# A change to a kernel

A Trainium2 kernel in raw Bass. Each change is traced through the code before it is run; then its result is given, and at the end why.

## The kernel

This version passes the check below. Parts that the changes do not touch are left out, as marked.

~~~python
from contextlib import ExitStack
import concourse.bass as bass
from concourse import mybir
ALU = mybir.AluOpType
ACT = mybir.ActivationFunctionType
AX_X = mybir.AxisListType.X
AX_XY = mybir.AxisListType.XY
F32 = mybir.dt.float32
F32R = mybir.dt.float32r
BF16 = mybir.dt.bfloat16
P = 128
EPS_RMS = 1e-6
EPS_LN = 1e-5
MASKED = -1e30
RINGS = {"bank": 8, "split": 1, "chain": 1, "max": 1, "summed": 1}
FIRST = 24
USES = {
    "stat": {"chain": 2}, "rms": {"chain": 3}, "norm": {}, "turn": {"bank": 1, "split": 1},
    "q0": {"bank": 1}, "k0": {"bank": 1}, "v0": {"bank": 1}, "ctx": {"bank": 1, "split": 1},
    "qs0": {"bank": 1, "max": 1, "summed": 1, "chain": 1}, "ln": {"chain": 2}, "mt": {"bank": 1},
    "tr0": {"bank": 1}, "pv0": {"bank": 1, "split": 1}, "wo": {"bank": 1},
    "ck": {"bank": 1}, "cv": {"bank": 1}, "q1": {"bank": 1}, "k1": {"bank": 1}, "v1": {"bank": 1},
# ... lines 23 to 27 left out
LOOP_ORDER_TEXT = """
# ... lines 29 to 37 left out
ACT_ORDER_TEXT = """
# ... lines 39 to 45 left out
DVE_ORDER_TEXT = """
# ... lines 47 to 54 left out
def step_of(word):
    name, *numbers = word.split(".")
    return (name, *map(int, numbers))
def steps(text):
    order, stages, banks = [], {}, {}
    for word in text.split():
        word, _, taken = word.partition(":")
        step = step_of(word.rstrip("+-"))
        order.append(step)
        stages[step] = {"+": 2, "-": 0}.get(word[-1], 1)
        banks[step] = [int(c) for c in taken]
    return order, stages, banks
def parts_of(text):
    items = []
    for word in text.split():
        word, _, part = word.partition("/")
        items.append((step_of(word), int(part) if part.isdigit() else part))
    return items
LOOP_ORDER, STAGES, BANKS = steps(LOOP_ORDER_TEXT)
ACT_ORDER, DVE_ORDER = parts_of(ACT_ORDER_TEXT), parts_of(DVE_ORDER_TEXT)
def stage_of(step):
    return STAGES[step]
# ... lines 77 to 111 left out
SUMMED = {1: ("qsA", "qsB"), 2: ("qs2",)}
CARRIED_SUMS = [step for step in LOOP_ORDER for k in SUMMED
                if step[0] in SUMMED[k] and (STAGES[step] + 1) % 3 < (STAGES["ln", k] + 1) % 3]
CARRIED = [(p, step) for step in LOOP_ORDER for p in sources(step) if (STAGES[p] + 1) % 3 < (STAGES[step] + 1) % 3]
# ... lines 116 to 121 left out
    for step, _ in ACT_ORDER:
        if step in inside and "split" in USES[step[0]]:
            given["split"].append((step, 0, 0))
    for step, _ in ACT_ORDER:
# ... lines 126 to 142 left out
def slot_uses(order):
    uses = {r: [0] * n for r, n in RINGS.items()}
    for r, given in signals(order).items():
        for _, _, s in given:
            uses[r][s] += 1
    return uses
class Counts:
    def __init__(self, order, before, per_turn, turn, past=None, settle=False, after=()):
        self.past, self.settle = past, settle
        self.after = after
        self.of = {step: {"place": k, **{r: [None] * n for r, n in USES[step[0]].items()}} for k, step in enumerate(order)}
        self.seen = set()
        for ring, given in signals(order).items():
# ... lines 156 to 163 left out
    def next(self, step):
        self.seen.add(step)
        return self.of[step]
    def source(self, step, reader):
        if STAGES[step] == STAGES[reader]:
            return self.of.get(step)
        return self.past.of.get(step) if self.past else None
def wait(eng, sem, value):
    if not (isinstance(value, int) and value < 1):
        eng.wait_ge(sem, value)
def decoder(nc, x, ctx, w, out):
    NB, T, C = x.shape
    S = ctx.shape[1]
    H = 16
    KT = C // P
    TT = T // P
# ... lines 180 to 182 left out
    MF = w["f1"].shape[1] // P
    assert (T, C, S, D0, D1) == (256, 256, 77, 64, 16)
    def part(*stages):
        return [step for step in LOOP_ORDER if stage_of(step) in stages]
# ... lines 187 to 189 left out
    before = {r: [FIRST if r == "bank" else 0] * n for r, n in RINGS.items()}
    turns = []
    for order, count, batch in parts:
        uses = slot_uses(order)
        turns.append((order, before, uses, count, batch))
        before = {r: [a + count * b for a, b in zip(before[r], uses[r])] for r in RINGS}
    with ExitStack() as stack:
        def sb(name, shape, dt=F32):
            return stack.enter_context(nc.sbuf_tensor(name, shape, dt))
        def sem(name):
            return stack.enter_context(nc.semaphore(name))
        ps = stack.enter_context(nc.psum_tensor("ps", [P, 8, 512], F32))
        split_names = ("wq0", "wv0", "mq", "mk", "mv", "mp", "cq", "cv", "cp", "f1")
        wh, wl = {}, {}
# ... lines 204 to 207 left out
        wk0 = sb("wk0", [P, KT, H * D0])
# ... lines 209 to 211 left out
        parted = {n: nc.dram_tensor("parted_" + n, [2, P, M0, C], F32, kind="Internal").ap() for n in ("wo0", "f2")}
        wck = sb("wck", [P, KT, C])
# ... lines 214 to 216 left out
        small = sb("small", [P, 20])
# ... lines 218 to 220 left out
        bias_h, minus_bias = sb("bias_h", [P, MF]), sb("minus_bias", [P, MF])
        qbias = sb("qbias", [P, 2, KT])
        kbias = sb("kbias", [P, 2, KT, 2])
        row = sb("row", [P, 3, C])
        head_of32 = sb("head_of32", [P, H], F32R)
        xin = sb("xin", [P, TT, C])
        cin = sb("cin", [P, C])
        stats = sb("stats", [P, 3, TT, 6])
        mv = sb("mv", [P, 3, TT, 2])
# ... lines 230 to 232 left out
        q0T = sb("q0T", [P, M0, T])
# ... lines 234 to 238 left out
        x1 = sb("x1", [P, TT, C])
# ... lines 240 to 254 left out
        over = sb("over", [P, TT, H])
        rows0 = sb("rows0", [P, 2, 4 * S])
        probs0 = sb("probs0", [P, 4, 512])
        probs1 = sb("probs1", [P, 8, 512])
        hTh, hTl = coTh, coTl
        gain = probs0[:, 0, 0:4 * KT].rearrange("p (g k) -> p g k", k=KT)
        shift = probs0[:, 1, 0:3 * KT].rearrange("p (g k) -> p g k", k=KT)
        bias = probs0[:, 2, 0:6 * KT].rearrange("p (g k) -> p g k", k=KT)
        stage_w = [probs1[:, 4 * i:4 * i + 4, :].rearrange("p a b -> p (a b)") for i in range(2)]
        full = [sem(f"full{i}") for i in range(RINGS["bank"])]
        free = [sem(f"free{i}") for i in range(RINGS["bank"])]
        maxed = sem("maxed")
        hi_done = sem("hi_done")
        logged, m_ready = [sem(f"logged{i}") for i in range(3)], [sem(f"m_ready{i}") for i in range(3)]
        aggregating = sem("aggregating")
        chain = sem("chain")
        x_in, xres_in, c_in = sem("x_in"), sem("xres_in"), sem("c_in")
        x_used, x1_used, c_used = sem("x_used"), sem("x1_used"), sem("c_used")
        stat_ready = [sem(f"stat_ready{i}") for i in range(3)]
        rstd_ready = [sem(f"rstd_ready{i}") for i in range(3)]
        norm_ready = [sem(f"norm_ready{i}") for i in range(3)]
        x1_ready, xr_ready = sem("x1_ready"), sem("xr_ready")
        y_ready, y_stored = sem("y_ready"), sem("y_stored")
        parts_out, summed_up = sem("parts_out"), sem("summed_up")
        tail_in = {"wo": sem("wo_in"), "f2": sem("f2_in")}
        w_in = [sem("w_in0"), sem("w_in1")]
        w_free = [sem("w_free0"), sem("w_free1")]
        w_hi, w_bias = sem("w_hi"), sem("w_bias")
        consts_in, consts_made, consts_ready = sem("consts_in"), sem("consts_made"), sem("consts_ready")
        bias_products, bias_read, setup_step = sem("bias_products"), sem("bias_read"), sem("setup_step")
        def bank(s):
            return ps[:, s, :]
        x_v = x.rearrange("b (t p) c -> b p t c", p=P)
        out_v = out.rearrange("b (t p) c -> b p t c", p=P)
        WEIGHTS = [("wq0", 0, None), ("wv0", None, None), ("f1", 3, 2),
                   ("mq", 1, 0), ("mk", 1, 0), ("mv", 1, 0), ("cq", 2, 1), ("cv", None, None),
                   ("mp", None, None), ("cp", None, None), ("wo0", None, None), ("f2", None, None)]
        BIAS = {"mq": 0, "mk": 1, "mv": 2, "cq": 3}
        def staged(i):
            rows, cols = w[WEIGHTS[i][0]].shape
            return stage_w[i % 2][:, 0:rows // P * cols].rearrange("p (k n) -> p k n", n=cols)
        def hidden_rows(k):
            return (xs if k < 4 else xr)[:, k // 2 % 2, k % 2 * P:(k % 2 + 1) * P]
        def orders(eng, run):
            past = None
            for k, (order, before, uses, count, batch) in enumerate(turns):
                if batch is not None:
                    after = turns[k + 1][0] if k + 1 < len(turns) else ()
                    past = Counts(order, before, None, 0, past, k + 1 < len(turns) and turns[k + 1][4] is None, after)
                    run(order, past, batch)
                else:
                    with eng.Fori(0, NB - 3) as i:
                        earlier = {r: [a - b for a, b in zip(before[r], uses[r])] for r in RINGS}
                        run(order, Counts(order, before, uses, i, Counts(order, earlier, uses, i), False, order),
                            (i + 1, i, i + 2))
                    last = {r: [a + (count - 1) * b for a, b in zip(before[r], uses[r])] for r in RINGS}
                    past = Counts(order, last, None, 0)
        def probs_slot(step, r):
            n = step[0]
            if n == "tr0":
                return probs0[:, 2 * r + step[2] % 2, :]
            return probs1[:, (4 if n == "skB" or n == "sk2" and step[1] == 0 else 0) + r, :]
        def rows_of_four(t, g):
            if t == 0:
                return rows0[:, g % 2, :]
            return q0T[:, 2 * g:2 * g + 2, :].rearrange("p a q -> p (a q)")[:, 0:4 * S]
        def norm_place(k, b, t):
            return (2, b * 2 + t + 1) if k == 1 else (1, b * 4 + 2 * k - 4 + t + 1)
        def split_tile(step):
            if step[0] == "ctx":
                return cTh[:], cTl[:], KT, S
            if step == ("turn", 0):
# ... lines 327 to 329 left out
            if step[0] == "pv":
                return zTh[:, step[2]:step[2] + 1, :], zTl[:, step[2]:step[2] + 1, :], 1, T
            ts = slice(step[2] * P, step[2] * P + P)
            if step[1] == 1:
                return z1Th[:, :, ts], z1Tl[:, :, ts], KT, P
            return zTh[:, :, ts], zTl[:, :, ts], KT, P
        block = stack.enter_context(nc.Block())
        @block.sync
        def _(sp):
            small = [(gain, "gains"), (shift, "shifts"), (bias, "biases"), (bias_h[:], "f1b"), (wk0[:], "wk0"),
                     (wck[:], "ck")]
            for tile, n in small:
                src = w[n]
                if n in ("wk0", "ck"):
                    src = src.rearrange("(k p) n -> p k n", p=P)
                sp.dma_start(tile, src).then_inc(consts_in, 16)
            sp.dma_start(row[:, :, :], w["rows"].unsqueeze(0).to_broadcast([P, 3, C])).then_inc(consts_in, 16)
            for i, (n, _g, _s) in enumerate(WEIGHTS):
                if i >= 2:
                    sp.wait_ge(w_free[i % 2], i // 2)
                    sp.wait_ge(w_bias, i - 1)
                sp.dma_start(staged(i), w[n].rearrange("(k p) n -> p k n", p=P)).then_inc(w_in[i % 2], 16)
            sp.dma_start(xin[:], x_v[0]).then_inc(x_in, 16)
            sp.dma_start(x1[:], x_v[0]).then_inc(xres_in, 16)
            sp.dma_start(cin[0:S, :], ctx[0]).then_inc(c_in, 16)
            def store_parts(n, value):
                i = [m for m, _, _ in WEIGHTS].index(n)
                sp.wait_ge(w_free[i % 2], i // 2 + 1)
                sp.dma_start(parted[n][0], tail_h[:].bitcast(F32)).then_inc(parts_out, 16)
                sp.dma_start(parted[n][1], tail_l[:].bitcast(F32)).then_inc(parts_out, 16)
                sp.wait_ge(parts_out, value)
            store_parts("wo0", 32)
            store_parts("f2", 64)
            def run(order, c, batch):
                for step in order:
                    b, u, n = batch[stage_of(step)], c.next(step), step[0]
                    more = not isinstance(b, int) or b + 1 < NB
                    if step == ("turn", 0) and more:
                        sp.wait_ge(x_used, b + 1)
                        sp.dma_start(xin[:], x_at(x_v, b + 1)).then_inc(x_in, 16)
                    elif n == "ctx" and more:
                        sp.wait_ge(c_used, b + 1)
                        sp.dma_start(cin[0:S, :], context_at(b + 1)).then_inc(c_in, 16)
                    elif n == "proj" and step[1] == 1 and ("proj", 1, 1 - step[2]) in c.seen and more:
                        sp.wait_ge(x1_used, b + 1)
                        sp.dma_start(x1[:], x_at(x_v, b + 1)).then_inc(xres_in, 16)
                    elif n == "f2" and (n, 1 - step[1]) in c.seen:
                        sp.wait_ge(y_ready, b * 2 + 2)
                        sp.dma_start(x_at(out_v, b), y[:]).then_inc(y_stored, 16)
            def x_at(tensor, b):
                if isinstance(b, int):
                    return tensor[b]
                return tensor[bass.ds(b, 1)].rearrange("a p t c -> (a p) t c")
            def context_at(b):
                return ctx[b] if isinstance(b, int) else ctx[bass.ds(b, 1)].rearrange("a s c -> (a s) c")
            orders(sp, run)
            sp.wait_ge(y_stored, 16 * NB + 16)
        @block.gpsimd
        def _(pool):
            nc.gpsimd.memset(ident[:], 0.0).then_inc(consts_made, 1)
            nc.gpsimd.memset(causal[:], 0.0).then_inc(consts_made, 1)
            nc.gpsimd.memset(minus_half[:], -0.5).then_inc(consts_made, 1)
            nc.gpsimd.memset(vc[:], 0.0).then_inc(consts_made, 1)
            nc.gpsimd.memset(v1[:], 0.0).then_inc(consts_made, 1)
            nc.gpsimd.memset(k0bd[:], 0.0).then_inc(consts_made, 1)
            pool.wait_ge(consts_made, 6)
            nc.gpsimd.affine_select(out=ident[:], in_=ident[:], compare_op=ALU.not_equal, fill=1.0, base=0,
                                    pattern=[[-1, P]], channel_multiplier=1).then_inc(consts_made, 1)
            nc.gpsimd.affine_select(out=causal[:], in_=causal[:], compare_op=ALU.is_ge, fill=MASKED, base=0,
                                    pattern=[[-1, P]], channel_multiplier=1).then_inc(consts_made, 1)
            pool.wait_ge(consts_made, 8)
            nc.gpsimd.tensor_copy(identb[:], ident[:]).then_inc(consts_made, 1)
            def inverse_root(stage, ready, ts):
                pool.wait_ge(stat_ready[stage], ready)
                nc.gpsimd.tensor_tensor(rstd[:, stage, ts], veps[:, stage, ts], minus_half[:, ts],
                                        ALU.pow).then_inc(rstd_ready[stage], 1)
            def load_parts(kind):
                n = "wo0" if kind == "wo" else "f2"
                nc.gpsimd.dma_start(tail_h[:], parted[n][0]).then_inc(tail_in[kind], 16)
                nc.gpsimd.dma_start(tail_l[:], parted[n][1]).then_inc(tail_in[kind], 16)
            pool.wait_ge(parts_out, 64)
            load_parts("wo")
            def run(order, c, batch):
                for step in order:
                    b, u, n = batch[stage_of(step)], c.next(step), step[0]
                    if n == "rms":
                        inverse_root(0, b + 1, slice(0, TT))
                    elif n == "stat":
                        k, t = step[1:]
                        inverse_root(*norm_place(k, b, t), slice(t, t + 1))
                    elif n == "norm" and step[1] > 1:
                        k, t = step[1:]
                        if k == 2 and t == 0:
                            pool.wait_ge(y_stored, b * 16 + 16)
                        pool.wait_ge(stat_ready[1], norm_place(k, b, t)[1])
                        nc.gpsimd.tensor_tensor(xr[:, t, :], xs[:, t, :], row[:, k - 1, :], ALU.add).then_inc(xr_ready, 1)
                        if step == ("norm", 2, 1) and ("wo", 0) in order:
                            load_parts("wo")
                    elif n == "norm" and step[1] == 1:
                        t = step[2]
                        pool.wait_ge(norm_ready[2], b * 2 + t + 1)
                        nc.gpsimd.tensor_tensor(x1[:, t, :], x1[:, t, :], row[:, 0, :], ALU.add).then_inc(x1_ready, 1)
                    if n in ("wo", "f2") and (n, 1 - step[1]) in c.seen:
                        done = {s: v for st in order if st[0] == n for s, v, _ in c.of[st]["bank"]}
                        for s, v in done.items():
                            pool.wait_ge(full[s], v)
                        later = [st[0] for st in (order if n == "wo" else ()) if st[0] == "f2"]
                        later += [st[0] for st in c.after if st[0] in ("wo", "f2")]
                        nc.gpsimd.tensor_tensor(passed[:], minus_half[:], minus_half[:], ALU.mult)
                        if later and not (later[0] == "wo" and ("norm", 2, 1) in c.after):
                            load_parts(later[0])
            orders(pool, run)
        @block.scalar
        def _(act):
            def copy(o, i):
                return nc.scalar.copy(o, i)
            def landed(u, j=0):
                s, v, _ = u["bank"][j]
                act.wait_ge(full[s], v)
                return s
            def value_columns(dst, src, s):
                for e in range(2):
                    ins = copy(dst[:, :, 2 * D1 * e:2 * D1 * e + D1],
                               src.rearrange("p (g e d) -> p e g d", e=2, d=D1)[:, e])
                ins.then_inc(free[s], 1)
            def exponential_sums(u, j, w, heads, width, signal=None):
                (s, _, _), (_, _, total) = u["bank"][j], u["max"][j]
                act.wait_ge(maxed, total)
                for i, (t, h) in enumerate(heads):
                    scores = bank(s)[:, i * width:(i + 1) * width]
                    ins = nc.scalar.activation(scores, scores, ACT.Exp, bias=negmax[w][:, t, h:h + 1],
                                               accum_out=sums[w][:, t, h:h + 1])
                ins.then_inc(signal or free[s], 1)
            def summed(c, reader):
                taken = [c.source(st, reader) for st in LOOP_ORDER if st[0] in SUMMED[reader[1]]]
                last = {}
                for of in taken:
                    for s, v, _ in of["bank"] if of else ():
                        last[s] = v
                for s, v in last.items():
                    act.wait_ge(free[s], v)
            def pair_keys(dst, s, width, which):
                for m in range(KT):
                    for e in range(2):
                        ins = nc.scalar.activation(dst[:, m, e, :], bank(s)[:, m * width:(m + 1) * width], ACT.Identity,
                                                   bias=kbias[:, which, m, e:e + 1], scale=parity[:, e:e + 1])
                ins.then_inc(free[s], 1)
            def run(order, c, batch):
                for step, r in ACT_ORDER:
# ... lines 479 to 481 left out
                    if n in ("turn", "ctx", "pv", "pv0"):
                        hi, _, rows, cols = split_tile(step)
                        s = landed(u)
                        copy(hi, bank(s)[:, 0:rows * cols].rearrange("p (a b) -> p a b", b=cols)).then_inc(hi_done, 1)
                    elif n == "q0":
                        s = landed(u)
# ... lines 488 to 496 left out
                    elif n == "v0":
                        s = landed(u)
                        copy(v0[0:S, 512 * step[1]:512 * step[1] + 512], bank(s)[0:S, :]).then_inc(free[s], 1)
                    elif n == "cv":
                        s = landed(u)
# ... lines 502 to 516 left out
                    elif n == "mt":
                        s = landed(u)
                        copy(maxT[:], bank(s)[:, 0:T]).then_inc(free[s], 1)
                    elif n == "tr0":
                        s, (t, g) = landed(u), step[1:]
# ... lines 522 to 530 left out
                    elif n == "q1":
                        s = landed(u)
                        for m in range(KT):
                            ins = nc.scalar.activation(q1T[:, m, :], bank(s)[:, m * T:(m + 1) * T], ACT.Identity,
                                                       bias=qbias[:, step[1] - 1, m:m + 1], scale=float(D1) ** -0.5)
                        ins.then_inc(free[s], 1)
                    elif n == "k1":
                        pair_keys(k1bd, landed(u), T, 0)
                    elif n == "ck":
                        pair_keys(kcbd, landed(u), S, 1)
                if c.settle:
                    for st in CARRIED_SUMS:
                        if st in c.of:
                            for s, v, _ in c.of[st]["bank"]:
                                act.wait_ge(free[s], v)
            act.wait_ge(consts_ready, 1)
            nc.scalar.preload_act_table_set("natural_log_exp_and_others")
            orders(act, run)
        @block.vector
        def _(dve):
            steps = [0]
            def done(ins):
                steps[0] += 1
                ins.then_inc(setup_step, 1)
                dve.wait_ge(setup_step, steps[0])
            dve.wait_ge(consts_in, 16 * 7)
            dve.wait_ge(consts_made, 9)
            evens = ident[:, :].rearrange("p (g e d) -> p e g d", e=2, d=D1)
            for e in range(2):
                done(nc.vector.tensor_reduce(parity[:, e:e + 1], evens[:, e], AX_XY, ALU.add))
            rows_of = ident[:, :].rearrange("p (g a h) -> p h g a", a=2, h=H)
            done(nc.vector.tensor_reduce(z[:, 0, 0:H], rows_of, AX_XY, ALU.add))
            done(nc.vector.tensor_copy(head_of32[:], z[:, 0, 0:H]))
            for i, (n, g, s) in enumerate(WEIGHTS):
                if n == "f2":
                    dve.wait_ge(parts_out, 32)
                dve.wait_ge(w_in[i % 2], 16 * (i // 2 + 1))
                src = staged(i)
                for k in range(src.shape[1]):
                    if g is None:
                        nc.vector.tensor_copy(wh[n][:, k, :], src[:, k, :]).then_inc(w_hi, 1)
                    else:
                        nc.vector.tensor_scalar(wh[n][:, k, :], src[:, k, :], gain[:, g, k:k + 1], None,
                                                ALU.mult).then_inc(w_hi, 1)
                count = sum(w[m].shape[0] // P for m, _, _ in WEIGHTS[:i + 1])
                dve.wait_ge(w_hi, count)
                for k in range(src.shape[1]):
                    scale = 1.0 if g is None else gain[:, g, k:k + 1]
                    ins = nc.vector.scalar_tensor_tensor(out=wl[n][:, k, :], in0=src[:, k, :], scalar=scale,
                                                         in1=wh[n][:, k, :].bitcast(F32), op0=ALU.mult, op1=ALU.subtract)
                ins.then_inc(w_free[i % 2], 1)
                if s is not None:
                    dve.wait_ge(bias_products, sum(1 for m in WEIGHTS[:i + 1] if m[2] is not None))
                    cols = src.shape[2] // P
                    dst = bias_h[:, :] if n == "f1" else bias[:, BIAS[n], :]
                    done(nc.vector.tensor_tensor(dst, ps[:, 0, 0:cols], dst, ALU.add))
                    dve.sem_inc(bias_read, 1)
                if n == "cv":
                    for e, src_bias in enumerate((2, 5)):
                        for k in range(KT):
                            done(nc.vector.tensor_copy(z[:, e, k * P:(k + 1) * P],
                                                       bias[:, src_bias, k:k + 1].to_broadcast([P, P])))
                    for k in range(MF):
                        done(nc.vector.tensor_copy(hidden_rows(k), bias_h[:, k:k + 1].to_broadcast([P, P])))
                    done(nc.vector.tensor_scalar(minus_bias[:], bias_h[:], -1.0, None, ALU.mult))
                    dve.sem_inc(bias_read, 1)
                if n in ("mp", "cp", "f2"):
                    e = ("mp", "cp", "f2").index(n)
                    dve.wait_ge(bias_products, 6 + e)
                    done(nc.vector.tensor_tensor(row[:, e, :], ps[:, 1 + e, 0:C], row[:, e, :], ALU.add))
            for e, i in enumerate((0, 3)):
                done(nc.vector.tensor_scalar(qbias[:, e, :], bias[:, i, :], float(D1) ** -0.5, None, ALU.mult))
            for e, i in enumerate((1, 4)):
                for half in range(2):
                    done(nc.vector.tensor_scalar(kbias[:, e, :, half], bias[:, i, :], parity[:, half:half + 1], None,
                                                 ALU.mult))
            for bank_free in free:
                dve.sem_inc(bank_free, FIRST)
            dve.sem_inc(consts_ready, 3)
            def link(u, j, ins):
                _, v, _ = u["chain"][j]
                ins.then_inc(chain, 1)
                dve.wait_ge(chain, v)
            def statistics(u, src, stage, eps, tiles=range(TT)):
                for t in tiles:
                    ins = nc.vector.bn_stats(stats[:, stage, t, :], src[:, t, :])
                link(u, 0, ins)
                dve.sem_inc(aggregating, 1)
# ... lines 619 to 629 left out
                ins.then_inc(stat_ready[stage], 1)
            def normalise(src, stage, value, dst, tiles=range(TT)):
                dve.wait_ge(rstd_ready[stage], value)
                for t in tiles:
                    if stage == 0:
                        ins = nc.vector.tensor_scalar(dst[:, t, :], src[:, t, :], rstd[:, 0, t:t + 1], None, ALU.mult)
                    else:
                        ins = nc.vector.tensor_scalar(dst[:, t, :], src[:, t, :], mv[:, stage, t, 0:1],
                                                      rstd[:, stage, t:t + 1], ALU.subtract, ALU.mult)
                ins.then_inc(norm_ready[stage], 1)
            def low_part(u, j, hi, lo, a, b, rows=P):
                (s, _, _), (_, _, n) = u["bank"][j], u["split"][j]
                dve.wait_ge(hi_done, n)
                src = bank(s)[0:rows, 0:a * b].rearrange("p (a b) -> p a b", b=b)
                nc.vector.tensor_tensor(lo, src, hi, ALU.subtract).then_inc(free[s], 1)
            def maxima(u, j, dst, heads, width):
                s, v, _ = u["bank"][j]
                dve.wait_ge(full[s], v)
                nc.vector.tensor_reduce(dst, bank(s)[:, 0:heads * width].rearrange("p (h k) -> p h k", h=heads),
                                        AX_X, ALU.max, negate=True).then_inc(maxed, 1)
            def run(order, c, batch):
                for step, r in DVE_ORDER:
# ... lines 652 to 654 left out
                    if n == "rms":
                        dve.wait_ge(x_in, b * 16 + 16)
                        statistics(u, xin, 0, EPS_RMS)
                    elif n == "stat":
# ... lines 659 to 681 left out
                    elif n == "qs0":
# ... lines 683 to 690 left out
                        nc.vector.tensor_tensor(rows_of_four(t, g).rearrange("p (h k) -> p h k", h=4),
                                                bank(s)[:, 0:4 * S].rearrange("p (h k) -> p h k", h=4),
                                                over[:, t, hs].unsqueeze(2).to_broadcast([P, 4, S]),
                                                ALU.mult).then_inc(free[s], 1)
                    elif n == "qs2":
                        maxima(u, r, negmax[1][:, step[1], :].rearrange("p (m r e) -> p r m e", m=KT, e=2)[:, r], 4, S)
# ... lines 697 to 708 left out
                    elif n == "wo":
                        (s, v, _), = u["bank"]
                        t = step[1]
                        dve.wait_ge(full[s], v)
                        dve.wait_ge(xres_in, b * 16 + 16)
                        nc.vector.tensor_tensor(x1[:, t, :], bank(s)[:, 0:C], x1[:, t, :],
                                                ALU.add).then_inc(free[s], 1)
# ... lines 716 to 730 left out
                    elif n == "h":
# ... lines 732 to 747 left out
                        ins.then_inc(free[s], 1)
                    elif n == "f2":
                        (s, v, _), = u["bank"]
                        t = step[1]
                        dve.wait_ge(full[s], v)
                        dve.wait_ge(xr_ready, b * 4 + 3 + t)
                        nc.vector.tensor_tensor(y[:, t, :], bank(s)[:, 0:C], xr[:, t, :],
                                                ALU.add).then_inc(y_ready, 1)
                        dve.wait_ge(y_ready, b * 2 + t + 1)
                        dve.sem_inc(free[s], 1)
            dve.sem_inc(y_stored, 16)
            orders(dve, run)
        @block.tensor
        def _(pe):
            pe.wait_ge(consts_in, 16 * 7)
            products = 0
            for i, (n, g, s) in enumerate(WEIGHTS):
                pe.wait_ge(w_in[i % 2], 16 * (i // 2 + 1))
                src = staged(i)
                if s is not None:
                    if products:
                        pe.wait_ge(bias_read, products)
                    for m in range(src.shape[2] // P):
                        for k in range(KT):
                            ins = pe.matmul(ps[:, 0, m:m + 1], src[:, k, m * P:(m + 1) * P], shift[:, s, k:k + 1],
                                            start=(k == 0), stop=(k == KT - 1))
                    ins.then_inc(bias_products, 1)
                    products += 1
                if n in ("mp", "cp", "f2"):
                    e = ("mp", "cp", "f2").index(n)
                    pe.wait_ge(bias_read, 6)
                    for k in range(src.shape[1]):
                        rows = hidden_rows(k) if n == "f2" else z[:, e, k * P:(k + 1) * P]
                        ins = pe.matmul(ps[:, 1 + e, 0:C], rows, src[:, k, :], start=(k == 0), stop=(k == src.shape[1] - 1))
                    ins.then_inc(bias_products, 1)
                pe.drain().then_inc(w_bias, 1)
            for _ in range(30):
                pe.wait_ge(consts_in, 16 * 7)
            pe.wait_ge(consts_ready, 1)
            for bank_full in full:
                pe.sem_inc(bank_full, FIRST)
            def take_bank(u, j=0):
                s, v, _ = u["bank"][j]
                wait(pe, free[s], v - 1)
                return s
            def landed(c, u, reader):
                last = {}
                found = [(st, c.source(st, reader)) for st in sources(reader)]
                for st, taken in sorted((x for x in found if x[1]), key=lambda x: (STAGES[x[0]] == STAGES[reader], x[1]["place"])):
                    for s, v, _ in taken["bank"]:
                        last[s] = v
                for s, v in last.items():
                    if s not in [x[0] for x in u["bank"][:1]]:
                        pe.wait_ge(free[s], v)
            def three(o, lh, ll, rh, rl, first, last):
                pe.matmul(o, lh, rh, start=first, stop=False)
                pe.matmul(o, lh, rl, start=False, stop=False)
                return pe.matmul(o, ll, rh, start=False, stop=last)
            def turn_tiles(s, src, tiles=range(TT)):
                for k in range(KT):
                    for t in tiles:
                        at = k * len(tiles) + t - tiles[0]
                        ins = pe.transpose(bank(s)[:, at * P:(at + 1) * P],
                                           src[:, t, k * P:(k + 1) * P], ident[:])
                return ins
            def columns_product(u, name, m0, th, tl):
                s = take_bank(u)
                for m in range(2):
                    for k in range(KT):
                        ws = slice((m0 + m) * P, (m0 + m + 1) * P)
                        ins = three(bank(s)[:, m * T:(m + 1) * T], wh[name][:, k, ws], wl[name][:, k, ws],
                                    th[:, k, :], tl[:, k, :], k == 0, k == KT - 1)
                ins.then_inc(full[s], 1)
            def rows_product(u, name, tiles, th, tl):
                s = take_bank(u)
                for i, t in enumerate(tiles):
                    ts = slice(t * P, (t + 1) * P)
                    for k in range(KT):
                        ins = three(bank(s)[:, i * C:(i + 1) * C], th[:, k, ts], tl[:, k, ts],
                                    wh[name][:, k, :], wl[name][:, k, :], k == 0, k == KT - 1)
                ins.then_inc(full[s], 1)
            def tail_product(u, th, tl, t):
                s = take_bank(u)
                ts = slice(t * P, (t + 1) * P)
                for k in range(M0):
                    ins = three(bank(s)[:, 0:C], th[:, k, ts], tl[:, k, ts], tail_h[:, k, :], tail_l[:, k, :],
                                k == 0, k == M0 - 1)
                ins.then_inc(full[s], 1)
            def run(order, c, batch):
                for step in order:
                    b, u, n = batch[stage_of(step)], c.next(step), step[0]
                    if n == "turn":
# ... lines 840 to 844 left out
                        else:
                            t = step[2]
                            place, count = norm_place(g, b, t)
                            pe.wait_ge(norm_ready[place], count)
                            ins = turn_tiles(s, z1 if g == 1 else z, range(t, t + 1))
                        ins.then_inc(full[s], 1)
                    elif n == "ctx":
                        s = take_bank(u)
                        pe.wait_ge(c_in, b * 16 + 16)
                        for k in range(KT):
                            ins = pe.transpose(bank(s)[:, k * S:(k + 1) * S], cin[0:S, k * P:(k + 1) * P],
# ... lines 856 to 979 left out
                    elif n == "pv":
# ... lines 981 to 983 left out
                        for e in range(2):
                            for r in range(4):
# ... lines 986 to 990 left out
                                else:
                                    p = probs_slot(("sk2", m), r)[0:S, e * T:(e + 1) * T]
                                    lhs = vc[0:S, h // 2, D1 * e:D1 * e + 32]
                                ins = pe.matmul(bank(s)[rows, 0:T], lhs, p, start=(e == 0), stop=(k == 2 and e == 1),
                                                skip_group_check=True)
                        for e in range(2 if k == 1 else 0):
                            for r in range(4):
                                rows = slice(32 * r, 32 * r + 32)
                                h = 8 * m + 2 * r + e
                                p = probs_slot(("skB",), r)[:, (2 * m + e) * P:(2 * m + e + 1) * P]
                                ins = pe.matmul(bank(s)[rows, P:T], v1[:, 1, h // 2, D1 * e:D1 * e + 32], p, start=False,
                                                stop=(e == 1), skip_group_check=True)
                        ins.then_inc(full[s], 1)
                    elif n == "wo":
                        landed(c, u, step)
                        pe.wait_ge(tail_in["wo"], b * 32 + 32)
                        tail_product(u, coTh, coTl, step[1])
                    elif n == "q1":
                        landed(c, u, step)
                        if step[1] == 1:
                            columns_product(u, "mq", 0, z1Th, z1Tl)
                        else:
                            columns_product(u, "cq", 0, zTh, zTl)
                    elif n == "k1":
                        landed(c, u, step)
                        columns_product(u, "mk", 0, z1Th, z1Tl)
                    elif n == "v1":
                        landed(c, u, step)
                        rows_product(u, "mv", range(TT), z1Th, z1Tl)
                    elif n == "proj":
                        k, t = step[1:]
                        landed(c, u, step)
                        rows_product(u, "mp" if k == 1 else "cp", range(t, t + 1), zTh, zTl)
                    elif n == "h":
                        landed(c, u, step)
                        columns_product(u, "f1", 2 * step[1], zTh, zTl)
                    elif n == "f2":
                        landed(c, u, step)
                        pe.wait_ge(tail_in["f2"], b * 32 + 32)
                        tail_product(u, hTh, hTl, step[1])
                if c.settle:
# ... lines 1032 to 1036 left out
def kernel(**inputs):
# ... lines 1038 to 1042 left out
    cols = lambda *vs: np.ascontiguousarray(
        np.stack([v.reshape(-1, P) for v in vs]).transpose(2, 0, 1))
# ... lines 1045 to 1059 left out
    for name, arr in arrays.items():
        aps[name.removesuffix("_dram")] = nc.dram_tensor(name, arr.shape, mybir.dt.from_np(arr.dtype), kind="ExternalInput").ap()
    out = nc.dram_tensor("out", g["x"].shape, F32, kind="ExternalOutput").ap()
# ... lines 1063 to 1066 left out
~~~

## The check

Each version is built for the chip and then run in the instruction-level simulator with its race detector on. The run must end, and the outputs must be finite and agree with the reference within bounds. A version can fail by a data race, a semaphore race, a deadlock, NaN or inf, wrong values, a read of memory that it has not written, or a refusal by the build. The simulator fills memory that was never written with NaN and refuses most reads of bytes that still belong to an earlier tile.

## Change 1, to the kernel above

~~~diff
--- before.py
+++ after.py
@@ -261,6 +261,7 @@
         shift = probs0[:, 1, 0:3 * KT].rearrange("p (g k) -> p g k", k=KT)
         bias = probs0[:, 2, 0:6 * KT].rearrange("p (g k) -> p g k", k=KT)
         stage_w = [probs1[:, 4 * i:4 * i + 4, :].rearrange("p a b -> p (a b)") for i in range(2)]
+        stage_w += [tile[:].rearrange("p k q -> p (k q)") for tile in (probs0, q0T)]
         full = [sem(f"full{i}") for i in range(RINGS["bank"])]
         free = [sem(f"free{i}") for i in range(RINGS["bank"])]
         maxed = sem("maxed")
@@ -276,23 +277,29 @@
         x1_ready, xr_ready = sem("x1_ready"), sem("xr_ready")
         y_ready, y_stored = sem("y_ready"), sem("y_stored")
         parts_out, summed_up = sem("parts_out"), sem("summed_up")
+        plain_in, rows_in = sem("plain_in"), sem("rows_in")
         tail_in = {"wo": sem("wo_in"), "f2": sem("f2_in")}
-        w_in = [sem("w_in0"), sem("w_in1")]
-        w_free = [sem("w_free0"), sem("w_free1")]
-        w_hi, w_bias = sem("w_hi"), sem("w_bias")
+        w_in = [sem(f"w_in{i}") for i in range(4)]
+        w_free = [sem(f"w_free{i}") for i in range(4)]
+        w_hi, w_bias, rows_spread = sem("w_hi"), sem("w_bias"), sem("rows_spread")
         consts_in, consts_made, consts_ready = sem("consts_in"), sem("consts_made"), sem("consts_ready")
         bias_products, bias_read, setup_step = sem("bias_products"), sem("bias_read"), sem("setup_step")
         def bank(s):
             return ps[:, s, :]
         x_v = x.rearrange("b (t p) c -> b p t c", p=P)
         out_v = out.rearrange("b (t p) c -> b p t c", p=P)
-        WEIGHTS = [("wq0", 0, None), ("wv0", None, None), ("f1", 3, 2),
-                   ("mq", 1, 0), ("mk", 1, 0), ("mv", 1, 0), ("cq", 2, 1), ("cv", None, None),
-                   ("mp", None, None), ("cp", None, None), ("wo0", None, None), ("f2", None, None)]
+        WEIGHTS = [("f1", 3, 2), ("f2", None, None), ("mq", 1, 0), ("mk", 1, 0), ("mv", 1, 0), ("cq", 2, 1),
+                   ("cv", None, None), ("mp", None, None), ("cp", None, None), ("wv0", None, None), ("wq0", 0, None),
+                   ("wo0", None, None)]
+        MULTIPLIED = [n for n, _, s in WEIGHTS if s is not None or n in ("f2", "mp", "cp")]
         BIAS = {"mq": 0, "mk": 1, "mv": 2, "cq": 3}
         def staged(i):
             rows, cols = w[WEIGHTS[i][0]].shape
-            return stage_w[i % 2][:, 0:rows // P * cols].rearrange("p (k n) -> p k n", n=cols)
+            return stage_w[i % 4][:, 0:rows // P * cols].rearrange("p (k n) -> p k n", n=cols)
+        def pieces(i):
+            n, g, _ = WEIGHTS[i]
+            tiles = w[n].shape[0] // P
+            return [slice(0, tiles)] if g is None else [slice(k, k + 1) for k in range(tiles)]
         def hidden_rows(k):
             return (xs if k < 4 else xr)[:, k // 2 % 2, k % 2 * P:(k % 2 + 1) * P]
         def orders(eng, run):
@@ -336,30 +343,30 @@
         block = stack.enter_context(nc.Block())
         @block.sync
         def _(sp):
-            small = [(gain, "gains"), (shift, "shifts"), (bias, "biases"), (bias_h[:], "f1b"), (wk0[:], "wk0"),
-                     (wck[:], "ck")]
-            for tile, n in small:
-                src = w[n]
-                if n in ("wk0", "ck"):
-                    src = src.rearrange("(k p) n -> p k n", p=P)
-                sp.dma_start(tile, src).then_inc(consts_in, 16)
-            sp.dma_start(row[:, :, :], w["rows"].unsqueeze(0).to_broadcast([P, 3, C])).then_inc(consts_in, 16)
-            for i, (n, _g, _s) in enumerate(WEIGHTS):
-                if i >= 2:
-                    sp.wait_ge(w_free[i % 2], i // 2)
-                    sp.wait_ge(w_bias, i - 1)
-                sp.dma_start(staged(i), w[n].rearrange("(k p) n -> p k n", p=P)).then_inc(w_in[i % 2], 16)
-            sp.dma_start(xin[:], x_v[0]).then_inc(x_in, 16)
-            sp.dma_start(x1[:], x_v[0]).then_inc(xres_in, 16)
-            sp.dma_start(cin[0:S, :], ctx[0]).then_inc(c_in, 16)
-            def store_parts(n, value):
+            small = [(gain, "gains"), (shift, "shifts"), (bias, "biases")]
+            def store_parts(n):
                 i = [m for m, _, _ in WEIGHTS].index(n)
-                sp.wait_ge(w_free[i % 2], i // 2 + 1)
+                sp.wait_ge(w_free[i % 4], i // 4 + 1)
                 sp.dma_start(parted[n][0], tail_h[:].bitcast(F32)).then_inc(parts_out, 16)
                 sp.dma_start(parted[n][1], tail_l[:].bitcast(F32)).then_inc(parts_out, 16)
-                sp.wait_ge(parts_out, value)
-            store_parts("wo0", 32)
-            store_parts("f2", 64)
+            sp.dma_start(bias_h[:], w["f1b"]).then_inc(consts_in, 16)
+            for tile, n in small:
+                sp.dma_start(tile, w[n]).then_inc(consts_in, 16)
+            for i, (n, _g, _s) in enumerate(WEIGHTS):
+                if i >= 4:
+                    sp.wait_ge(w_free[i % 4], i // 4)
+                    sp.wait_ge(w_bias, i - 3)
+                sp.dma_start(staged(i), w[n].rearrange("(k p) n -> p k n", p=P)).then_inc(w_in[i % 4], 16)
+                if n == "f2":
+                    sp.dma_start(row[:, :, :], w["rows"].unsqueeze(0).to_broadcast([P, 3, C])).then_inc(rows_in, 16)
+                if n == "cq":
+                    store_parts("f2")
+            sp.dma_start(xin[:], x_v[0]).then_inc(x_in, 16)
+            sp.dma_start(cin[0:S, :], ctx[0]).then_inc(c_in, 16)
+            for tile, n in ((wk0, "wk0"), (wck, "ck")):
+                sp.dma_start(tile[:], w[n].rearrange("(k p) n -> p k n", p=P)).then_inc(plain_in, 16)
+            sp.dma_start(x1[:], x_v[0]).then_inc(xres_in, 16)
+            store_parts("wo0")
             def run(order, c, batch):
                 for step in order:
                     b, u, n = batch[stage_of(step)], c.next(step), step[0]
@@ -407,8 +414,6 @@
                 n = "wo0" if kind == "wo" else "f2"
                 nc.gpsimd.dma_start(tail_h[:], parted[n][0]).then_inc(tail_in[kind], 16)
                 nc.gpsimd.dma_start(tail_l[:], parted[n][1]).then_inc(tail_in[kind], 16)
-            pool.wait_ge(parts_out, 64)
-            load_parts("wo")
             def run(order, c, batch):
                 for step in order:
                     b, u, n = batch[stage_of(step)], c.next(step), step[0]
@@ -436,6 +441,8 @@
                         later = [st[0] for st in (order if n == "wo" else ()) if st[0] == "f2"]
                         later += [st[0] for st in c.after if st[0] in ("wo", "f2")]
                         nc.gpsimd.tensor_tensor(passed[:], minus_half[:], minus_half[:], ALU.mult)
+                        if isinstance(b, int):
+                            pool.wait_ge(parts_out, 64)
                         if later and not (later[0] == "wo" and ("norm", 2, 1) in c.after):
                             load_parts(later[0])
             orders(pool, run)
@@ -543,6 +550,18 @@
                         if st in c.of:
                             for s, v, _ in c.of[st]["bank"]:
                                 act.wait_ge(free[s], v)
+            act.wait_ge(consts_in, 16 * 4)
+            for i, (n, g, s) in enumerate(WEIGHTS):
+                act.wait_ge(w_in[i % 4], 16 * (i // 4 + 1))
+                if n == "wo0":
+                    act.wait_ge(parts_out, 32)
+                src = staged(i)
+                for k in pieces(i):
+                    if g is None:
+                        nc.scalar.copy(wh[n][:, k, :], src[:, k, :]).then_inc(w_hi, 1)
+                    else:
+                        nc.scalar.activation(wh[n][:, k, :], src[:, k, :], ACT.Copy,
+                                             scale=gain[:, g, k.start:k.stop]).then_inc(w_hi, 1)
             act.wait_ge(consts_ready, 1)
             nc.scalar.preload_act_table_set("natural_log_exp_and_others")
             orders(act, run)
@@ -553,7 +572,7 @@
                 steps[0] += 1
                 ins.then_inc(setup_step, 1)
                 dve.wait_ge(setup_step, steps[0])
-            dve.wait_ge(consts_in, 16 * 7)
+            dve.wait_ge(consts_in, 16 * 4)
             dve.wait_ge(consts_made, 9)
             evens = ident[:, :].rearrange("p (g e d) -> p e g d", e=2, d=D1)
             for e in range(2):
@@ -562,25 +581,15 @@
             done(nc.vector.tensor_reduce(z[:, 0, 0:H], rows_of, AX_XY, ALU.add))
             done(nc.vector.tensor_copy(head_of32[:], z[:, 0, 0:H]))
             for i, (n, g, s) in enumerate(WEIGHTS):
-                if n == "f2":
-                    dve.wait_ge(parts_out, 32)
-                dve.wait_ge(w_in[i % 2], 16 * (i // 2 + 1))
                 src = staged(i)
-                for k in range(src.shape[1]):
-                    if g is None:
-                        nc.vector.tensor_copy(wh[n][:, k, :], src[:, k, :]).then_inc(w_hi, 1)
-                    else:
-                        nc.vector.tensor_scalar(wh[n][:, k, :], src[:, k, :], gain[:, g, k:k + 1], None,
-                                                ALU.mult).then_inc(w_hi, 1)
-                count = sum(w[m].shape[0] // P for m, _, _ in WEIGHTS[:i + 1])
-                dve.wait_ge(w_hi, count)
-                for k in range(src.shape[1]):
-                    scale = 1.0 if g is None else gain[:, g, k:k + 1]
+                dve.wait_ge(w_hi, sum(len(pieces(j)) for j in range(i + 1)))
+                for k in pieces(i):
+                    scale = 1.0 if g is None else gain[:, g, k.start:k.stop]
                     ins = nc.vector.scalar_tensor_tensor(out=wl[n][:, k, :], in0=src[:, k, :], scalar=scale,
                                                          in1=wh[n][:, k, :].bitcast(F32), op0=ALU.mult, op1=ALU.subtract)
-                ins.then_inc(w_free[i % 2], 1)
+                ins.then_inc(w_free[i % 4], 1)
                 if s is not None:
-                    dve.wait_ge(bias_products, sum(1 for m in WEIGHTS[:i + 1] if m[2] is not None))
+                    dve.wait_ge(bias_products, MULTIPLIED.index(n) + 1)
                     cols = src.shape[2] // P
                     dst = bias_h[:, :] if n == "f1" else bias[:, BIAS[n], :]
                     done(nc.vector.tensor_tensor(dst, ps[:, 0, 0:cols], dst, ALU.add))
@@ -590,13 +599,16 @@
                         for k in range(KT):
                             done(nc.vector.tensor_copy(z[:, e, k * P:(k + 1) * P],
                                                        bias[:, src_bias, k:k + 1].to_broadcast([P, P])))
+                    dve.sem_inc(rows_spread, 1)
+                if n == "f1":
                     for k in range(MF):
                         done(nc.vector.tensor_copy(hidden_rows(k), bias_h[:, k:k + 1].to_broadcast([P, P])))
                     done(nc.vector.tensor_scalar(minus_bias[:], bias_h[:], -1.0, None, ALU.mult))
-                    dve.sem_inc(bias_read, 1)
+                    dve.sem_inc(rows_spread, 1)
                 if n in ("mp", "cp", "f2"):
                     e = ("mp", "cp", "f2").index(n)
-                    dve.wait_ge(bias_products, 6 + e)
+                    dve.wait_ge(bias_products, MULTIPLIED.index(n) + 1)
+                    dve.wait_ge(rows_in, 16)
                     done(nc.vector.tensor_tensor(row[:, e, :], ps[:, 1 + e, 0:C], row[:, e, :], ALU.add))
             for e, i in enumerate((0, 3)):
                 done(nc.vector.tensor_scalar(qbias[:, e, :], bias[:, i, :], float(D1) ** -0.5, None, ALU.mult))
@@ -759,10 +771,10 @@
             orders(dve, run)
         @block.tensor
         def _(pe):
-            pe.wait_ge(consts_in, 16 * 7)
+            pe.wait_ge(consts_in, 16 * 4)
             products = 0
             for i, (n, g, s) in enumerate(WEIGHTS):
-                pe.wait_ge(w_in[i % 2], 16 * (i // 2 + 1))
+                pe.wait_ge(w_in[i % 4], 16 * (i // 4 + 1))
                 src = staged(i)
                 if s is not None:
                     if products:
@@ -775,15 +787,16 @@
                     products += 1
                 if n in ("mp", "cp", "f2"):
                     e = ("mp", "cp", "f2").index(n)
-                    pe.wait_ge(bias_read, 6)
+                    pe.wait_ge(rows_spread, 1 if n == "f2" else 2)
                     for k in range(src.shape[1]):
                         rows = hidden_rows(k) if n == "f2" else z[:, e, k * P:(k + 1) * P]
                         ins = pe.matmul(ps[:, 1 + e, 0:C], rows, src[:, k, :], start=(k == 0), stop=(k == src.shape[1] - 1))
                     ins.then_inc(bias_products, 1)
                 pe.drain().then_inc(w_bias, 1)
             for _ in range(30):
-                pe.wait_ge(consts_in, 16 * 7)
+                pe.wait_ge(consts_in, 16 * 4)
             pe.wait_ge(consts_ready, 1)
+            pe.wait_ge(plain_in, 32)
             for bank_full in full:
                 pe.sem_inc(bank_full, FIRST)
             def take_bank(u, j=0):
@@ -1003,7 +1016,8 @@
                         ins.then_inc(full[s], 1)
                     elif n == "wo":
                         landed(c, u, step)
-                        pe.wait_ge(tail_in["wo"], b * 32 + 32)
+                        if not isinstance(b, int) or b:
+                            pe.wait_ge(tail_in["wo"], b * 32)
                         tail_product(u, coTh, coTl, step[1])
                     elif n == "q1":
                         landed(c, u, step)
~~~

### Trace

1. The diff, hunk by hunk.
 - Hunk 1: two more staging tiles are added to `stage_w`, namely `probs0` and `q0T`, flattened.
 - Hunk 2: `plain_in`, `rows_in` and `rows_spread` are new; `w_in` and `w_free` grow to four; `WEIGHTS` is reordered; `MULTIPLIED` and `pieces` are new; `staged` uses `i % 4`.
 - Hunk 3 (sync): `small` shrinks to three plus `bias_h`; four stagings are issued before any wait; `row`, `wk0` and `wck` load later; `store_parts` loses its final wait.
 - Hunks 4 and 5 (gpsimd): the initial `load_parts("wo")` goes; a wait on `parts_out` 64 is added after the wo and f2 steps.
 - Hunk 6 (scalar): a set-up loop writes `wh` and signals `w_hi`.
 - Hunks 7 to 9 (vector): the high-part writes go; the counts use `pieces` and `MULTIPLIED`; `hidden_rows` is filled at f1.
 - Hunks 10 to 12 (tensor): the waits on `consts_in`, `w_in`, `rows_spread` and `plain_in` change; the wo wait becomes `b * 32`, skipped at b = 0.

2. Sizes of the new staging tiles. `probs0` is [128, 4, 512], which is 2048 fp32 per partition. `q0T` is [128, M0, T]; `tail_product` loops over M0 tiles, and H * D0 / P gives 16 * 64 / 128 = 8, so 8 * 256 = 2048. The largest weights are f1 (2 tiles of MF * 128 columns) and f2, wq0, wv0, wo0. Loops elsewhere index `hidden_rows(k)` up to 8 tiles, so MF is 8 and f1 takes 2 * 1024 = 2048. Every weight fits, and no new SBUF tensor is allocated.

3. Slots, by hand: i=0 f1 slot 0; 1 f2 slot 1; 2 mq slot 2; 3 mk slot 3; 4 mv slot 0; 5 cq slot 1; 6 cv slot 2; 7 mp slot 3; 8 cp slot 0; 9 wv0 slot 1; 10 wq0 slot 2; 11 wo0 slot 3. Slot 2 is `probs0`.

4. Does anything else live in `probs0` during set-up? The lines just above the addition say so: `gain = probs0[:, 0, 0:4 * KT]`, `shift = probs0[:, 1, 0:3 * KT]`, `bias = probs0[:, 2, 0:6 * KT]`. KT is 256 / 128 = 2. In flattened elements per partition, gain is 0 to 7, shift is 512 to 517 and bias is 1024 to 1035. The diff leaves these three definitions where they are.

5. What does mq at i=2 write? `staged(2)` is `stage_w[2][:, 0:rows // P * cols]`. mq has KT = 2 row tiles (the product loops over k in KT with 2 column tiles of 128), so 2 * 256 = 512 elements, 0 to 511. That range contains all eight gain columns.

6. What orders that DMA against gain? The sync queue issues `sp.dma_start(tile, w[n]).then_inc(consts_in, 16)` for gains, then the weight loop. The guard is `if i >= 4`, so i = 0 to 3 are issued with no wait. The gains DMA and the mq DMA write the same bytes, both from sync, with no semaphore between them. The Trainium skill's DMA page states that two DMAs through the same engine or queue are not ordered in completion; only the completion semaphore orders them. This is an unordered write after write.

7. Is there also an unordered read? For i=0, ACT waits `consts_in` 64 and `w_in[0]` 16, then runs `nc.scalar.activation(wh[n][:, k, :], ..., scale=gain[:, g, k.start:k.stop])` with g = 3, reading elements 6 and 7 of `probs0`. Neither wait concerns mq, whose completion raises `w_in[2]`. DVE's f1 subtraction reads the same gain columns through `scale`. So the mq DMA may land before, during or after these reads. No line orders them.

8. Does the overlap end there? At i=2 ACT itself waits `w_in[2]` 16, so mq has landed, and then reads `gain` with g = 1, elements 2 and 3, which by then may hold mq numbers. Later wq0 at i=10 fills all 2048 elements, which covers `bias`; `qbias` and `kbias` read `bias` after the loop. Values would be wrong even on an orderly schedule. cv at i=6 takes 0 to 511 only and leaves bias alone. The wrong values are a consequence behind the race.

9. Set-up waits elsewhere: could a deadlock come before? Sync at i=4 needs `w_free[0]` 1 and `w_bias` 1. ACT makes f1 in two pieces, so `w_hi` is 2, DVE subtracts and raises `w_free[0]`. PE's f1 products raise `bias_products` to 1 and its drain raises `w_bias`. DVE raises `bias_read` and then `rows_spread` to 1, after which PE starts f2. The `rows_in` wait is met by the row DMA issued just after f2's staging. `store_parts("f2")` after cq waits `w_free[1]` 1, already met at i=5. No cycle appears.

10. `MULTIPLIED` is f1, f2, mq, mk, mv, cq, mp, cp, so PE's increments reach 1 to 8 in that order and DVE's `index + 1` agrees. PE's `bias_read` waits of 1 to 4 follow DVE's four increments for f1, mq, mk, mv. mp waits `rows_spread` 2, raised at cv. These close.

11. The tail parts: ACT waits `parts_out` 32 before the wo0 high part, so f2's two stores have finished. The wo0 stores wait for `w_free[3]` 3, raised by DVE at i=11. The first wo step takes the tail tiles left from wo0, and PE follows `consts_ready`. The next load overwrites them only after `parts_out` 64. `tail_in["wo"]` at `b * 32` matches one load fewer. `plain_in` 32 covers `wk0` and `wck`, which PE reads afterwards. The aliasing of `tail_h` with `wh["wo0"]` sits in omitted lines and does not alter the finding.

12. New operands: the ACT copy with a [128, 1] `scale` reads SBUF and writes SBUF, as the Trainium skill's ScalarE page allows. Nothing there points to a refusal.

13. Weighing: the unordered writes to `probs0[:, 0, 0:8]` by the gains and mq DMAs, with ACT and DVE reads of gain beside them, exist on every schedule and arise among the first instructions issued. The overwritten gain and bias would give wrong values, but only at the final comparison. With a race detector on, the forecast is a data race on the gain columns of `probs0`.

Verdict before the run: it fails with a data race (chance of passing: 3 in 100).

### Result

The version failed with a data race.

~~~text
RaceCondition: Single-core race (core 0)
WRITE(probs0) without proper synchronization with prior op WRITE(probs0) that updates consts_in to 32, but this WRITE only waited on consts_in >= 0. Both are SDMA packets (numbered per (queue, engine) ring, over the whole run, in the order their producers registered them): prior is packets on HWDGE queue of SP (qSPDynamicHW) engines 0,1,2,3,4,5,6,7,8,9,10,11,12,13,14,15 (#1 on engine 0); current is packets on HWDGE queue of SP (qSPDynamicHW) engines 0,1,2,3,4,5,6,7,8,9,10,11,12,13,14,15 (#7 on engine 0): same ring (engine 0), but no packet from #1 up to (not including) #7 carries DMB or WB, an [cut]
Prior Instruction I-53 :  SP DMACopy out=[dt.float32@probs0_set:[[2048, 128], [1, 8]]] in=[dt.float32@gains_dram_set:[[8, 128], [1, 8]]] queue=qSPDynamicHW mode=Copy oob_is_err=True cce_op=AluOpType.bypass single_packet=False ant_dge_precooked=True  update:S[consts_in]+=16
Current Instruction I-59 :  SP DMACopy out=[dt.float32@probs0_set:[[2048, 128], [256, 2], [1, 256]]] in=[dt.float32@mq_dram_set:[[256, 128], [32768, 2], [1, 256]]] queue=qSPDynamicHW mode=Copy oob_is_err=True cce_op=AluOpType.bypass single_packet=False ant_dge_precooked=True  update:S[w_in2]+=16
~~~

## Trying a fix

Step 6 found this: I-53 is the `gains` DMA raising `consts_in` to 32, and I-59 is the unguarded `mq` DMA updating `w_in2`, both on `probs0`; the message is cut. `gain` and `bias` must leave the staging tile, or the tile the staging ring, since step 8's later overwrites would defeat an added wait.

~~~diff
--- before.py
+++ after.py
@@ -258,7 +258,7 @@
         probs1 = sb("probs1", [P, 8, 512])
         hTh, hTl = coTh, coTl
-        gain = probs0[:, 0, 0:4 * KT].rearrange("p (g k) -> p g k", k=KT)
-        shift = probs0[:, 1, 0:3 * KT].rearrange("p (g k) -> p g k", k=KT)
-        bias = probs0[:, 2, 0:6 * KT].rearrange("p (g k) -> p g k", k=KT)
+        gain = rows0[:, 0, 0:4 * KT].rearrange("p (g k) -> p g k", k=KT)
+        shift = rows0[:, 1, 0:3 * KT].rearrange("p (g k) -> p g k", k=KT)
+        bias = rows0[:, 1, P:P + 6 * KT].rearrange("p (g k) -> p g k", k=KT)
         stage_w = [probs1[:, 4 * i:4 * i + 4, :].rearrange("p a b -> p (a b)") for i in range(2)]
         stage_w += [tile[:].rearrange("p k q -> p (k q)") for tile in (probs0, q0T)]
~~~

`rows0` is no staging slot, and its printed writer is DVE's `qs0`, which follows DVE's set-up waits on `w_hi` and `bias_products`, hence all set-up reads by ACT and PE. The three views are disjoint, end below 308 columns and take no new space. The remaining risk is an omitted use of `rows0`, or a fault in the new tail-load order or the ACT set-up that this race hid; the traced counts make both unlikely. Chance of passing: 82 in 100.

The patched version passed the check.

The run confirms that moving `gain`, `shift` and `bias` into `rows0` cures the fault and clears the later overwrites with it; the patched version was not run on a chip. The patch adds no wait and gives up nothing: `probs0` stays staging slot 2 and the ring keeps four slots. Taking `probs0` out of staging would be another place, at the price of a slot. No run tested the change's other hunks alone.

## Why change 1 failed

Two DMAs issued on one queue may finish their writes in either order; a wait on the first one's completion semaphore before the second is issued orders them, and sharing the queue does not. The rule is on the Trainium skill's DMA page, and the shared bytes come from the code.

Before the change `stage_w` held only views of `probs1`, so no staging DMA wrote `probs0`. The `tr0` slots lie in it, and ACT runs that step only after `consts_ready`; the write itself is in left-out lines.

The values need a second rule: data must stay in place until its last read. Staging breaks it whatever the order of the DMAs, so the views have to move or the tile has to leave the ring.

On a chip. A chip would be harmed too. Even with the DMAs in order, mq overwrites the gains that mq's own scaling reads, and wq0 later covers `bias` before `qbias` and `kbias` are made (not run).

The trace in hindsight. The forecast was right. Steps 5 and 6 decided it, and both hold: the overlap in columns and the missing wait are what the run reported.

Step 2 is loose: "Loops elsewhere index `hidden_rows(k)` up to 8 tiles" rests on an inferred MF, since the f1 shape is not printed. The finding does not need it, because the message prints mq as two runs of 256. Step 11 leaves the aliasing of `tail_h` to omitted lines.

The patched version keeps the four slots and the waits of steps 9 to 11 as they were traced, and its run raises no objection to them.

To carry over. When a tile is given a second use as a staging buffer, list every view already cut from it and check that each view's load and its last read are ordered before the first staging DMA that overlaps it, or its first write after the last read of the staged data; a shared queue does not order one DMA's writes after another's, while a wait on the first one's completion semaphore does.
